# A change to a kernel

A Trainium2 kernel in Tile. Each change is traced through the code before it is run; then its result is given, and at the end why.

## The inputs

From the reference program:

~~~python
kernel_name = 'mk_gps_d4_gnn_r8_c858e6'
~~~

The reference program's inputs, by name, type and shape:

~~~text
x: float32 [1250, 512]
src: int32 [21250]
dst: int32 [21250]
edge_attr_2: float32 [21250, 2]
edge_weight: float32 [21250]
L0_gnn_Wl: float32 [3, 512, 512]
L0_gnn_bl: float32 [3, 512]
L0_gnn_Wr: float32 [3, 512, 512]
L0_gnn_br: float32 [3, 512]
L0_gnn_We: float32 [3, 2, 512]
L0_gnn_att: float32 [3, 512]
L0_gnn_b_out: float32 [3, 512]
L0_gnn_gamma: float32 [3, 512]
L0_gnn_beta: float32 [3, 512]
L0_mix_W_qkv: float32 [512, 1536]
L0_mix_W_out: float32 [512, 512]
L0_mix_b_out: float32 [512]
L0_ffn_gate_w: float32 [1, 512, 8]
L0_ffn_experts: float32 [8, 512, 512]
L1_gnn_W1: float32 [512, 1024]
L1_gnn_att_src1: float32 [4, 256]
L1_gnn_att_dst1: float32 [4, 256]
L1_gnn_b1: float32 [1024]
L1_gnn_W2: float32 [1024, 1024]
L1_gnn_att_src2: float32 [4, 256]
L1_gnn_att_dst2: float32 [4, 256]
L1_gnn_b2: float32 [1024]
L1_gnn_fcW: float32 [1024, 512]
L1_gnn_fcb: float32 [512]
L1_mix_Wq: float32 [512, 512]
L1_mix_Wk: float32 [512, 512]
L1_mix_Wv: float32 [512, 512]
L1_mix_W1: float32 [512, 512]
L1_mix_W2: float32 [512, 512]
L1_ffn_gate_w: float32 [8, 512]
L1_ffn_gate_b: float32 [8]
L1_ffn_sw1: float32 [2, 256, 512]
L1_ffn_sb1: float32 [2, 256]
L1_ffn_sw2: float32 [2, 512, 256]
L1_ffn_sb2: float32 [2, 512]
L1_ffn_rw1: float32 [8, 256, 512]
L1_ffn_rb1: float32 [8, 256]
L1_ffn_rw2: float32 [8, 512, 256]
L1_ffn_rb2: float32 [8, 512]
L2_gnn_W_bases: float32 [512, 256]
L2_gnn_W_comb: float32 [512, 32]
L2_gnn_b_comb: float32 [32]
L2_gnn_conv_bias: float32 [512]
L2_gnn_W_res: float32 [512, 512]
L2_gnn_b_res: float32 [512]
L2_gnn_gamma: float32 [512]
L2_gnn_beta: float32 [512]
L2_mix_W_qkv: float32 [1536, 512]
L2_mix_W_out: float32 [512, 512]
L2_mix_b_out: float32 [512]
L2_ffn_rc_w1: float32 [512, 512, 3]
L2_ffn_rc_b1: float32 [512]
L2_ffn_rc_w2: float32 [10, 512, 3]
L2_ffn_rc_b2: float32 [10]
L2_ffn_sh_w1: float32 [256, 512, 9]
L2_ffn_sh_b1: float32 [256]
L2_ffn_sh_w2: float32 [512, 256, 1]
L2_ffn_sh_b2: float32 [512]
L2_ffn_e_w1: float32 [10, 512, 256]
L2_ffn_e_b1: float32 [10, 256]
L2_ffn_e_w2: float32 [10, 256, 512]
L2_ffn_e_b2: float32 [10, 512]
L2_ffn_ln_g: float32 [512]
L2_ffn_ln_b: float32 [512]
L3_gnn_W: float32 [512, 512]
L3_gnn_b: float32 [512]
L3_mix_w_qkv: float32 [1536, 512]
L3_mix_w_out: float32 [512, 512]
L3_mix_b_out: float32 [512]
L3_ffn_Wg: float32 [512, 32]
L3_ffn_W1: float32 [32, 512, 512]
L3_ffn_b1: float32 [32, 512]
L3_ffn_W2: float32 [32, 512, 512]
L3_ffn_b2: float32 [32, 512]
~~~

## The kernel

This version passes the check below. Parts that the changes do not touch are left out, as marked.

~~~python
from contextlib import ExitStack
import numpy as np
import concourse.bacc as bacc
import concourse.bass as bass
import concourse.tile as tile
from concourse import mybir
from concourse.bass_utils import run_bass_kernel_spmd
F32 = mybir.dt.float32
F32R = mybir.dt.float32r
BF16 = mybir.dt.bfloat16
F16 = mybir.dt.float16
I32 = mybir.dt.int32
U32 = mybir.dt.uint32
U16 = mybir.dt.uint16
AF = mybir.ActivationFunctionType
ALU = mybir.AluOpType
AX = mybir.AxisListType
N = 1250
D = 512
NT = 10
NP = NT * 128
LAST = N - (NT - 1) * 128
E = 21250
# ... lines 24 to 29 stand in the diff
GE = 4
NG = 54
T = NG * GE
BIG = 2.0 ** 100
SLICES = ((0, 512), (512, 512), (1024, 256))
CSL = ((0, 417), (417, 417), (834, 416))
CAP = 98
def rows(t):
    return LAST if t == NT - 1 else 128
class Net:
    def __init__(self, ctx, tc, I):
        self.tc, self.nc, self.I = tc, tc.nc, I
        nc = self.nc
        self.const = ctx.enter_context(tc.tile_pool(name="const", bufs=1))
        self.dram = ctx.enter_context(
            tc.tile_pool(name="dram", bufs=1, space=bass.MemoryType.DRAM))
        self.wp = ctx.enter_context(tc.tile_pool(name="weights", bufs=4))
        self.bp = ctx.enter_context(tc.tile_pool(name="biases", bufs=5))
        self.ps = ctx.enter_context(
            tc.tile_pool(name="psum", bufs=4, space=bass.MemoryType.PSUM))
        self.sm = ctx.enter_context(tc.tile_pool(name="small", bufs=2))
# ... lines 51 to 53 left out
        self.ones = c.tile([128, 128], F32, name="ones")
        nc.vector.memset(self.ones, 1.0)
        ji = c.tile([128, 128], F32, name="iota_free")
        nc.gpsimd.iota(ji, pattern=[[1, 128]], base=0, channel_multiplier=0,
                       allow_small_or_imprecise_dtypes=True)
        self.iota = ji
        pi = c.tile([128, 1], F32, name="iota_part")
        nc.gpsimd.iota(pi, pattern=[[0, 1]], base=0, channel_multiplier=1,
                       allow_small_or_imprecise_dtypes=True)
        self.part = pi
        self.ident = c.tile([128, 128], F32, name="ident")
        nc.vector.tensor_scalar(self.ident, ji, pi, None, op0=ALU.is_equal)
        self.identb = c.tile([128, 128], BF16, name="identb")
        nc.vector.tensor_copy(self.identb, self.ident)
        self.tri = c.tile([128, 128], F32, name="tri")
        nc.vector.tensor_scalar(self.tri, ji, pi, None, op0=ALU.is_gt)
        self.pair = c.tile([128, 128], F32, name="pair")
# ... lines 71 to 76 stand in the diff
            nc.gpsimd.memset(self.heads8[0:64, f, 2 * f:2 * f + 1], 1.0)
            nc.gpsimd.memset(self.heads8[64:128, f, 2 * f + 1:2 * f + 2], 1.0)
        self.rows8 = c.tile([8, 4, 128], F32, name="rows8")
        q = self.tp([8, 4, 128])
        for f in range(4):
            nc.tensor.transpose(q[:, f, :], self.heads8[:, f, :], self.ident)
        nc.vector.tensor_copy(self.rows8, q)
        self.dummy = c.tile([128, NT], F32, name="dummy")
        nc.vector.memset(self.dummy, 0.0)
        nc.vector.tensor_scalar(self.dummy[:, NT - 1:NT], pi, float(LAST), None, op0=ALU.is_ge)
    def mm(self, shape=(128, 512), dt=F32):
        return self.ps.tile(list(shape), dt, tag="mm", name="mm")
    def tp(self, shape, dt=F32):
        return self.ps.tile(list(shape), dt, tag="tp", name="tp")
    def evac(self, out, psum):
        self._evac ^= 1
        if self._evac:
            self.nc.scalar.copy(out, psum)
        else:
            self.nc.vector.tensor_copy(out, psum)
    def weight(self, src, k, n):
        w = self.wp.tile([128, k, n], F32, tag="w", name="w")
        self.nc.sync.dma_start(w, src.rearrange("(k p) n -> p k n", p=128))
        return w
    def rowvec(self, src, n=D):
        b = self.bp.tile([128, n], F32, tag="b", name="b")
        self.nc.sync.dma_start(b, src.unsqueeze(0).to_broadcast([128, n]))
        return b
    def colvec(self, src, k):
        b = self.sm.tile([128, k], F32, tag="cv%d" % k, name="cv")
        self.nc.sync.dma_start(b, src.rearrange("(k p) -> p k", p=128))
        return b
    def transpose_tile(self, dst, src, n=4):
        p = self.tp([128, n, 128])
        for c in range(n):
            self.nc.tensor.transpose(p[:, c, :], src[:, c * 128:(c + 1) * 128], self.ident)
        self.evac(dst, p)
# ... lines 114 to 116 left out
    def nat(self, xT, w, t, k=4, n0=0, n=512):
        p = self.mm([128, n])
        for c in range(k):
            self.nc.tensor.matmul(p, lhsT=xT[:, c, t * 128:(t + 1) * 128],
                                  rhs=w[:, c, n0:n0 + n], start=c == 0, stop=c == k - 1)
        return p
    def feat(self, w, xT, f, s, n, k=4):
        p = self.mm([128, n])
        for c in range(k):
            self.nc.tensor.matmul(p, lhsT=w[:, c, f * 128:(f + 1) * 128],
                                  rhs=xT[:, c, s:s + n], start=c == 0, stop=c == k - 1)
        return p
# ... lines 129 to 143 left out
    def layernorm(self, xn, xnT=None):
# ... lines 145 to 150 left out
    def gather(self, out, table, idx):
        self.nc.gpsimd.indirect_dma_start(
            out=out, out_offset=None, in_=table,
            in_offset=bass.IndirectOffsetOnAxis(ap=idx, axis=0),
            bounds_check=table.shape[0] - 1, oob_is_err=False)
    def scatter(self, table, idx, src, group):
        i = self.nc.gpsimd.indirect_dma_start(
            out=table, out_offset=bass.IndirectOffsetOnAxis(ap=idx, axis=0),
            in_=src, in_offset=None, bounds_check=table.shape[0] - 1, oob_is_err=False)
        self.tc.add_to_no_dep_group(group, i.ins)
        self.tc.declare_no_dep(i.ins, group=group, reason="rows of one group differ")
# ... lines 162 to 165 left out
    def prepare_edges(self):
# ... lines 167 to 177 left out
        with self.tc.tile_pool(name="prep", bufs=1, side="right") as t1:
# ... lines 179 to 197 left out
            tot = t1.tile([128, NB + 2], F32, name="tot")
# ... lines 199 to 203 left out
            before = t1.tile([128, NB], F32, name="before")
            nc.vector.tensor_scalar(before, tot[:, :NB], tot[:, 0:1], -1.0, op0=ALU.subtract,
                                    op1=ALU.mult)
            ni = t1.tile([128, NB], I32, name="ni")
# ... lines 208 to 214 left out
            end = t1.tile([128, NB], F32, name="end")
# ... lines 216 to 221 left out
            oh = t1.tile([NG, NB], F32, name="oh")
# ... lines 223 to 230 left out
            place = t1.tile([NG, 1], F32, name="place")
# ... lines 232 to 324 left out
        with self.tc.tile_pool(name="sort", bufs=1) as p:
# ... lines 326 to 357 left out
            tot = p.tile([128, NB], F32, name="tot")
# ... lines 359 to 361 left out
            base = p.tile([128, NB], F32, name="base")
            nc.vector.tensor_scalar(base, start, 128.0 * GE, -1.0, op0=ALU.mult, op1=ALU.add)
            nc.vector.tensor_tensor(base, base, before, op=ALU.add)
            slot = p.tile([128, EC], F32, name="slot")
            nc.vector.tensor_scalar(slot, ge[:, NB, :], float(1 << 23), None, op0=ALU.mult)
            tmp = p.tile([128, EC], F32, name="tmp")
# ... lines 368 to 392 left out
        with self.tc.tile_pool(name="oh", bufs=2) as p, \
                self.tc.tile_pool(name="oh1", bufs=1) as p1:
            parts = p1.tile([128, T, 3, 4], BF16, name="parts")
            rest = p1.tile([128, T, 4], F32, name="rest")
# ... lines 397 to 433 left out
        with self.tc.tile_pool(name="mean", bufs=1) as p1:
            zero = p1.tile([128, RUN * 2 // 128], F32, name="zero")
# ... lines 436 to 444 left out
            cm = p1.tile([128, NT], F32, name="cm")
# ... lines 446 to 472 left out
        wide = p.tile([128, NP], F16, tag="wide", name="wide", bufs=1)
        nc.gpsimd.iota(wide, pattern=[[1, NP]], base=0, channel_multiplier=0,
                       allow_small_or_imprecise_dtypes=True)
# ... lines 476 to 484 left out
                ohs = p.tile([128, NP], BF16, tag="ohs", name="ohs", bufs=2)
# ... lines 486 to 508 left out
        with self.tc.tile_pool(name="la", bufs=1) as p, \
# ... lines 510 to 564 left out
                den = tmp.tile([8, 512], F32, tag="den", name="den", bufs=1)
# ... lines 566 to 583 left out
    def gatv2(self, cur):
        nc, I = self.nc, self.I
        W = D + 1
        with self.tc.tile_pool(name="gat", bufs=3) as p, \
# ... lines 588 to 654 left out
                def load(g):
                    xl = p.tile([128, GE, W], F32, tag="xl", name="xl", bufs=6)
                    for j in range(GE):
                        t = g * GE + j
                        self.gather(xl[:, j, :], L["tl"][:, :], self.srcI[:, t:t + 1])
                    hl = p.tile([128, 2, D], F32R, tag="hl", name="hl")
                    row = nc.sync.value_load(self.blkI[0:1, g:g + 1], min_val=0,
                                             max_val=(NB - 1) * BN)
                    nc.sync.dma_start(hl[:BN].bitcast(F32), L["tr"][bass.ds(row, BN)])
                    nc.sync.dma_start(hl[BN:].bitcast(F32), L["tr"][NB * BN:])
                    nb = p.tile([128, GE * 128], BF16, tag="nb", name="nb", bufs=4)
                    nc.sync.dma_start(nb, self.nbt[g])
                    s = p.tile([128, GE * 128], F32R, tag="oh", name="oh")
                    nc.sync.dma_start(s[BN:].bitcast(F32),
                                      self.eat[:, g * GE * 128:(g + 1) * GE * 128])
                    G[g] = {"xl": xl, "hl": hl, "nb": nb, "s": s}
# ... lines 671 to 674 left out
                    lg = p.tile([128, GE], F32, tag="lg", name="lg")
# ... lines 676 to 702 left out
                    nc.vector.tensor_tensor(d["lg"], d["lg"], d["xl"][:, :, D], op=ALU.add)
                    nc.vector.tensor_tensor(d["lg"], d["lg"], L["ae"][:, g * GE:(g + 1) * GE],
                                            op=ALU.add)
# ... lines 706 to 717 left out
                    den = p.tile([128, 1], F32, tag="den", name="den", bufs=4)
# ... lines 719 to 770 left out
            def finish(L, k, nxt):
                gb = []
# ... lines 773 to 825 left out
    def layer0_attn(self):
        nc, I = self.nc, self.I
        with self.tc.tile_pool(name="l0", bufs=1) as p:
            xn = p.tile([128, NT, D], F32, name="xn")
            with self.tc.tile_pool(name="edge", bufs=1, side="right") as pe:
                self.edge_pool = pe
                self.prepare_edges()
                with self.tc.tile_pool(name="l0t", bufs=1) as pt:
                    xnT = pt.tile([128, 4, NP], F32, name="xnT")
# ... lines 835 to 845 left out
            self.gatv2(xn)
# ... lines 847 to 859 left out
    def layer0_ffn(self):
        nc, I = self.nc, self.I
        M = N // 8
        RM = NP // 8
        buf = self.dram.tile([8 * RM, D], F32, name="l0moe_in")
        obuf = self.dram.tile([8 * RM, D], F32, name="l0moe_out")
        with self.tc.tile_pool(name="l0f", bufs=1) as p, \
                self.tc.tile_pool(name="l0ft", bufs=2) as tmp:
            g1 = ExitStack()
            pg = g1.enter_context(self.tc.tile_pool(name="l0g", bufs=1))
            xn = p.tile([128, NT, D], F32, name="xn")
            xnT = p.tile([128, 4, NP], F32, name="xnT")
            zero = pg.tile([128, D], F32, name="zero")
# ... lines 873 to 878 stand in the diff
            K = pg.tile([128, NT, 8], F32, name="K")
            nc.vector.memset(K[:, NT - 1, :], 0.0)
            for t in range(NT):
                r = rows(t)
                g = self.nat(xnT, gw, t, n=8)
                nc.vector.tensor_scalar(K[:r, t, :], g[:r], 1e-10, None, op0=ALU.max)
            for it in range(8):
                tot = self.tp([128, NT * 8])
                nc.tensor.matmul(tot, lhsT=self.ones, rhs=K.rearrange("p t e -> p (t e)"),
                                 start=True, stop=True)
                cs = tmp.tile([128, 8], F32, tag="cs", name="cs")
                nc.vector.tensor_reduce(cs, tot.rearrange("p (t e) -> p e t", e=8), AX.X, ALU.add)
                nc.vector.reciprocal(cs, cs)
                nc.vector.tensor_tensor(K, K, cs.unsqueeze(1).to_broadcast([128, NT, 8]),
                                        op=ALU.mult)
                rs = tmp.tile([128, NT], F32, tag="rsum", name="rsum")
                nc.vector.tensor_reduce(rs, K, AX.X, ALU.add)
                nc.vector.tensor_tensor(rs, rs, self.dummy, op=ALU.add)
                nc.vector.reciprocal(rs, rs)
                nc.vector.tensor_tensor(K, K, rs.unsqueeze(2).to_broadcast([128, NT, 8]),
                                        op=ALU.mult)
            KT = pg.tile([8, NP], F32, name="KT")
            for t in range(NT):
                q = self.tp([8, 128])
                nc.tensor.transpose(q, K[:, t, :], self.ident)
                self.evac(KT[:, t * 128:(t + 1) * 128], q)
            work = [KT[:, :N]]
            for i in range(2):
                w = pg.tile([8, N], F32, name="work%d" % i)
                work.append(w)
            cur = 0
            for i in range(0, M, 8):
                m8 = tmp.tile([8, 8], F32, tag="m8", name="m8")
# ... lines 912 to 924 left out
            base = pg.tile([8, 1], F32, name="base")
# ... lines 926 to 941 left out
            place = p.tile([128, NT, 2], F32, name="place")
# ... lines 943 to 955 left out
            putI = p.tile([128, NT, 2], I32, name="putI")
            nc.vector.tensor_copy(putI, place)
            nc.vector.tensor_scalar(place, place, float(8 * RM - 1), None, op0=ALU.min)
            getI = p.tile([128, NT, 2], I32, name="getI")
# ... lines 960 to 992 left out
    def add_scaled(self, t, psum, gate):
        r = rows(t)
        x = self.x[:r, t, :]
        self.nc.vector.scalar_tensor_tensor(x, psum[:r], gate[:r], x, op0=ALU.mult, op1=ALU.add)
    def global_attention(self, xn, xnT, steps):
        nc, I = self.nc, self.I
        with self.tc.tile_pool(name="ga", bufs=3) as big, \
# ... lines 1000 to 1069 left out
        nc, I = self.nc, self.I
        with self.tc.tile_pool(name="al", bufs=2) as p, \
# ... lines 1072 to 1095 left out
        with self.tc.tile_pool(name="lc", bufs=3) as p:
# ... lines 1097 to 1100 left out
                neg = p.tile([128, NP], BF16, tag="neg", name="neg")
# ... lines 1102 to 1108 left out
            neg = p.tile([128, NP], BF16, tag="neg", name="neg", bufs=3)
# ... lines 1110 to 1116 left out
        nc.vector.scalar_tensor_tensor(top, top, 0.2, top, op0=ALU.mult, op1=ALU.max)
# ... lines 1118 to 1122 left out
        nc, I = self.nc, self.I
        names = ["L1_gnn_%s%d" % (n, layer) for n in ("W", "att_src", "att_dst", "b")]
        with self.tc.tile_pool(name="gd", bufs=2) as p, \
# ... lines 1126 to 1133 left out
                top = p.tile([128, NT], F32, tag="top", name="top")
# ... lines 1135 to 1172 left out
    def layer1_attn(self):
        nc, I = self.nc, self.I
        h1 = self.dram.tile([1024, NP], F32, name="h1")
        ntab = self.dram.tile([NP, NP], BF16, name="ntab")
        with ExitStack() as late:
            with self.tc.tile_pool(name="l1a", bufs=1) as p:
                xnT = p.tile([128, 4, NP], F32, name="xnT")
                with self.tc.tile_pool(name="l1b", bufs=1) as pb:
                    xn = pb.tile([128, NT, D], F32, name="xn")
# ... lines 1182 to 1187 left out
                pg = late.enter_context(self.tc.tile_pool(name="l1g", bufs=1, side="right"))
# ... lines 1189 to 1192 left out
                with self.tc.tile_pool(name="l1c", bufs=3) as po:
# ... lines 1194 to 1199 left out
            with self.tc.tile_pool(name="l1d", bufs=1) as p, \
                    self.tc.tile_pool(name="l1e", bufs=2) as po:
                hT = p.tile([128, 8, NP], F32, name="hT")
# ... lines 1203 to 1218 left out
                self.gat_dense(hT, 8, 2, C, ntab, project)
    def top2(self, p, v):
        nc = self.nc
        n = v.shape[1]
        m8 = p.tile([128, 8], F32, tag="m8", name="m8")
        nc.vector.max(m8, v)
        i8 = p.tile([128, 8], U32, tag="i8", name="i8")
        nc.vector.max_index(i8, m8, v)
        f8 = p.tile([128, 8], F32, tag="f8", name="f8")
        nc.vector.tensor_copy(f8, i8)
        oh = []
        for j in range(2):
            o = p.tile([128, n], F32, tag="oh%d" % j, name="oh")
            nc.vector.tensor_scalar(o, self.iota[:, :n], f8[:, j:j + 1], None, op0=ALU.is_equal)
            oh.append(o)
        return m8, f8, oh
    def softmax(self, p, psum, n, bias=None):
        nc = self.nc
        e = p.tile([128, n], F32, tag="sme", name="sme")
        if bias is not None:
            nc.vector.tensor_tensor(e, psum, bias, op=ALU.add)
        else:
            nc.vector.tensor_copy(e, psum)
        m = p.tile([128, 1], F32, tag="smm", name="smm")
        nc.vector.tensor_reduce(m, e, AX.X, ALU.max)
        nc.vector.tensor_scalar(m, m, -1.0, None, op0=ALU.mult)
        z = p.tile([128, 1], F32, tag="smz", name="smz")
        nc.scalar.activation(e, e, AF.Exp, bias=m, accum_out=z)
# ... lines 1247 to 1252 stand in the diff
                self.tc.tile_pool(name="l1ft", bufs=2) as tmp:
            xn = p.tile([128, NT, D], F32, name="xn")
            xnT = p.tile([128, 4, NP], F32, name="xnT")
            self.layernorm(xn, xnT)
# ... lines 1257 to 1281 stand in the diff
                                             AF.Gelu, bias=b[:, f:f + 1])
                return hT
            hs, ws = [], []
            for i in range(2):
                hs.append(hidden(I["L1_ffn_sw1T"][i], I["L1_ffn_sb1"][i]))
                ws.append(self.weight(I["L1_ffn_sw2T"][i], 2, D))
            for t in range(NT):
                ts = slice(t * 128, (t + 1) * 128)
                y = self.mm()
                for i in range(2):
                    for f in range(2):
                        nc.tensor.matmul(y, lhsT=hs[i][:, f, ts], rhs=ws[i][:, f, :],
# ... lines 1294 to 1304 stand in the diff
            xnT = p.tile([128, 4, NP], F32, name="xnT")
            with self.tc.tile_pool(name="l2n", bufs=1) as pn:
                xn = pn.tile([128, NT, D], F32, name="xn")
                self.layernorm(xn, xnT)
            self.linear_attention(
                xnT, I["L2_mix_W_qkvT"], I["L2_mix_W_outT"], I["L2_mix_b_out"], 1.0,
                lambda o, d: nc.vector.tensor_scalar(o, d, 1e-4, None, op0=ALU.max))
            with self.tc.tile_pool(name="egc", bufs=2) as tmp, \
                    self.tc.tile_pool(name="egc1", bufs=1) as p1:
# ... lines 1314 to 1317 left out
                nc.vector.reciprocal(dinv, dinv)
                wb = self.weight(I["L2_gnn_W_bases"], 4, 256)
                wc = self.weight(I["L2_gnn_W_comb"], 4, 32)
                wr = self.weight(I["L2_gnn_W_res"], 4, D)
                bc = self.rowvec(I["L2_gnn_b_comb"], 32)
                b1 = self.rowvec(I["L2_gnn_conv_bias"])
# ... lines 1324 to 1326 left out
                for t in range(NT):
                    nc.vector.tensor_scalar(bases[:, t, :], self.nat(xnT, wb, t, n=256),
                                            dinv[:, t:t + 1], None, op0=ALU.mult)
                    nc.vector.tensor_tensor(comb[:, t, :], self.nat(xnT, wc, t, n=32), bc,
                                            op=ALU.add)
                out = p1.tile([128, NT, D], F32, name="out")
                for t in range(NT):
                    o = out[:, t, :]
                    nc.vector.tensor_tensor(o, self.nat(xnT, wr, t), b1, op=ALU.add)
# ... lines 1336 to 1359 left out
    def layer2_ffn(self):
        nc, I = self.nc, self.I
        with self.tc.tile_pool(name="l2f", bufs=1) as p:
# ... lines 1363 to 1366 left out
            xT = xp[:, :, 4:4 + NP]
            self.layernorm(z, xT)
# ... lines 1369 to 1375 left out
            nc.vector.memset(sh[:, :, N:], 0.0)
            lgT = p.tile([10, NP], F32, name="lgT")
            nc.vector.memset(lgT[:, N:], 0.0)
            with self.tc.tile_pool(name="l2c", bufs=2) as cp, \
                    self.tc.tile_pool(name="l2c1", bufs=1) as cp1:
                b1 = self.colvec(I["L2_ffn_rc_b1"], 4)
                rc = cp1.tile([128, 4, N + 2], F32, name="rc")
                nc.vector.memset(rc[:, :, 0:1], 0.0)
                nc.vector.memset(rc[:, :, N + 1:], 0.0)
                for f in range(4):
                    w = cp.tile([128, 12, 128], F32, tag="cw", name="cw")
                    nc.sync.dma_start(w, I["L2_ffn_rc_w1p"][f])
                    for s, n in CSL:
                        y = self.mm([128, n])
                        conv(y, w, xp, 3, 3, s, n)
                        nc.scalar.activation(rc[:, f, 1 + s:1 + s + n], y, AF.Gelu,
                                             bias=b1[:, f:f + 1])
                w = cp1.tile([128, 12, 10], F32, name="rw2")
                nc.sync.dma_start(w, I["L2_ffn_rc_w2p"])
                rb2 = cp1.tile([10, 1], F32, name="rb2")
                nc.sync.dma_start(rb2, I["L2_ffn_rc_b2"].unsqueeze(1))
                for s, n in CSL:
# ... lines 1398 to 1403 stand in the diff
                    nc.sync.dma_start(w, I["L2_ffn_sh_w1p"][f])
                    for s, n in CSL:
# ... lines 1406 to 1414 stand in the diff
            ws = self.weight(I["L2_ffn_sh_w2T"], 2, D)
# ... lines 1416 to 1466 stand in the diff
                for t in range(NT):
                    c = z[:, t, :]
                    nc.vector.tensor_scalar(c, c, mv[:, t, 0:1], rs[:, t:t + 1],
                                            op0=ALU.subtract, op1=ALU.mult)
                    nc.gpsimd.tensor_tensor(c, c, ga, op=ALU.mult)
                    nc.gpsimd.tensor_tensor(c, c, be, op=ALU.add)
                    self.add_to_x(t, c)
    def layer3_attn(self):
        nc, I = self.nc, self.I
        with self.tc.tile_pool(name="l3", bufs=1) as p:
            xnT = p.tile([128, 4, NP], F32, name="xnT")
            with self.tc.tile_pool(name="l3n", bufs=1) as pn:
                xn = pn.tile([128, NT, D], F32, name="xn")
                self.layernorm(xn, xnT)
            th = self.dram.tile([NP, D], F32, name="gcn_h")
            H = self.dram.tile([NP, D], F32, name="gcn_sum")
            with self.tc.tile_pool(name="gcn", bufs=2) as tmp:
# ... lines 1484 to 1490 left out
                nc.vector.reciprocal(dinv, dinv)
                nc.vector.tensor_tensor(dinv, dinv, pos, op=ALU.mult)
                w = self.weight(I["L3_gnn_W"], 4, D)
                for t in range(NT):
                    o = tmp.tile([128, D], F32, tag="o", name="o")
                    nc.vector.tensor_scalar(o, self.nat(xnT, w, t), dinv[:, t:t + 1], None,
# ... lines 1497 to 1503 left out
                for g in range(NG):
                    next(steps, None)
                    y = self.tp([128, D])
                    for j in range(GE):
# ... lines 1508 to 1510 left out
                        oh = tmp.tile([128, 128], F32, tag="oh", name="oh", bufs=4)
# ... lines 1512 to 1522 left out
            with self.tc.tile_pool(name="gcno", bufs=3) as tmp:
# ... lines 1524 to 1530 left out
    def layer3_ffn(self):
        nc, I = self.nc, self.I
        NE, ROWS = 32, 32 * CAP
        buf = self.dram.tile([ROWS, D], F32, name="moe_in")
        obuf = self.dram.tile([ROWS, D], F32, name="moe_out")
        with self.tc.tile_pool(name="l3f", bufs=1) as p, \
                self.tc.tile_pool(name="l3ft", bufs=3) as tmp:
            zero = p.tile([128, ROWS * D // 1024], F32, name="zero")
            nc.gpsimd.memset(zero, 0.0)
            flat = buf.rearrange("(a r) d -> a (r d)", a=8)
            for a in range(8):
                nc.scalar.dma_start(flat[a].rearrange("(p b) -> p b", p=128), zero)
            xn = p.tile([128, NT, D], F32, name="xn")
# ... lines 1544 to 1546 left out
            with self.tc.tile_pool(name="l3r", bufs=1) as pr:
                xnT = pr.tile([128, 4, NP], F32, name="xnT")
# ... lines 1549 to 1552 left out
                for t in range(NT):
                    pb = self.softmax(tmp, self.nat(xnT, wg, t, n=NE), NE)
                    m8, f8, oh = self.top2(tmp, pb)
# ... lines 1556 to 1560 left out
                    both = tmp.tile([128, NE], F32, tag="both", name="both")
                    nc.vector.tensor_tensor(both, oh[0], oh[1], op=ALU.add)
                    rank = self.tp([128, NE])
# ... lines 1564 to 1583 left out
            b1 = p.tile([128, NE, 4], F32, name="b1")
            nc.sync.dma_start(b1, I["L3_ffn_b1p"])
            for e in range(NE):
                w1 = self.weight(I["L3_ffn_W1"][e], 4, D)
                w2 = self.weight(I["L3_ffn_W2"][e], 4, D)
                b2 = self.rowvec(I["L3_ffn_b2"][e])
                er = slice(e * CAP, (e + 1) * CAP)
                xe = tmp.tile([CAP, D], F32, tag="xe", name="xe")
                nc.sync.dma_start(xe, buf[er, :])
                xT = tmp.tile([128, 4, CAP], F32, tag="xT", name="xT")
# ... lines 1594 to 1598 left out
                hT = tmp.tile([128, 4, CAP], F32, tag="hT", name="hT")
                for f in range(4):
                    nc.scalar.activation(hT[:, f, :], self.feat(w1, xT, f, 0, CAP), AF.Relu,
                                         bias=b1[:, e, f:f + 1])
# ... lines 1603 to 1616 left out
            nc.vector.tensor_tensor(w0, w0, some.unsqueeze(2).to_broadcast([128, NT, 2]),
                                    op=ALU.mult)
            for t in range(NT):
                self.add_scaled(t, xn[:, t, :], none[:, t:t + 1])
                for j in range(2):
                    g = tmp.tile([128, D], F32, tag="g", name="g", bufs=4)
                    self.gather(g, obuf[:, :], destI[:, t, j:j + 1])
                    self.add_scaled(t, g, w0[:, t, j:j + 1])
def layout(inputs):
    a = {k: np.asarray(v) for k, v in inputs.items()}
    n = 128 * EC
    src, dst = np.zeros(n, np.int32), np.full(n, 4096, np.int32)
    src[:E], dst[:E] = a.pop("src"), a.pop("dst")
    src[E:E2] = dst[E:E2] = np.arange(N)
    edata = np.zeros((n, 4), np.float32)
    edata[:E, 0:2] = a.pop("edge_attr_2")
    edata[:E, 2] = 1.0
    edata[:E, 3] = a.pop("edge_weight")
    edata[E:E2, 3] = 1.0
    a["src2"], a["dst2"] = src.reshape(128, EC), dst.reshape(128, EC)
    a["edata"] = edata.reshape(128, EC, 4)
    bits = np.zeros((E + RUN + 1, 6), np.int32)
    bits[:E, 0], bits[:E, 1] = src[:E], dst[:E]
    bits[:E, 2:6] = edata[:E].view(np.int32)
    a["etab"] = bits
    dst1 = np.full(128 * ED + 1, 4096, np.int32)
    dst1[:E] = dst[:E]
    a["dst1"], a["dst1n"] = dst1[:-1].reshape(128, ED), dst1[1:].reshape(128, ED)
    for name in ("L1_mix_Wq", "L1_mix_Wk", "L1_mix_Wv", "L1_mix_W1", "L1_mix_W2",
# ... lines 1646 to 1651 stand in the diff
                          .transpose(2, 3, 1, 0).reshape(128, 12, 10))
    a["L2_ffn_sh_w1p"] = (a.pop("L2_ffn_sh_w1").reshape(2, 128, 4, 128, 9)
                          .transpose(0, 3, 4, 2, 1).reshape(2, 128, 36, 128))
    a["L2_ffn_sh_w2T"] = a.pop("L2_ffn_sh_w2")[:, :, 0].T
    a["L3_ffn_b1p"] = a.pop("L3_ffn_b1").reshape(32, 4, 128).transpose(2, 0, 1)
    return {k: np.ascontiguousarray(v) for k, v in a.items()}
def kernel(**inputs):
    arrays = layout(inputs)
    nc = bacc.Bacc("TRN2", target_bir_lowering=False, num_devices=1)
    I = {k: nc.dram_tensor(k, v.shape, mybir.dt.from_np(v.dtype), kind="ExternalInput").ap()
         for k, v in arrays.items()}
    out = nc.dram_tensor("out", (N, D), F32, kind="ExternalOutput").ap()
    with tile.TileContext(nc) as tc, ExitStack() as ctx:
# ... lines 1665 to 1668 left out
        net.count_pool = net.count_ctx.enter_context(
            tc.tile_pool(name="count", bufs=1, side="right"))
# ... lines 1671 to 1680 left out
~~~

## The check

Each version is built for the chip and then run in the instruction-level simulator with its race detector on. The run must end, and the outputs must be finite and agree with the reference within bounds. A version can fail by a data race, a semaphore race, a deadlock, NaN or inf, wrong values, a read of memory that it has not written, or a refusal by the build. The simulator fills memory that was never written with NaN and refuses most reads of bytes that still belong to an earlier tile. Tile gives a tile its slot at its first write; tiles of one tag take their slots in the order in which the code first writes them, while other ready work may be reordered; a deadlock over slots is found when the kernel is built.

## Change 1, to the kernel above

~~~diff
--- before.py
+++ after.py
@@ -24,6 +24,7 @@
 E2 = E + N
 EC = 176
 ED = 168
+RT = 29
 RUN = 512
 BN = 120
 NB = 11
@@ -71,6 +72,8 @@
         nc.vector.memset(self.pair, 0.0)
         nc.vector.memset(self.pair[0:64, 0:64], 1.0)
         nc.vector.memset(self.pair[64:128, 64:128], 1.0)
+        self.rin = self.dram.tile([RT * 128, D], F32, name="routed_in")
+        self.rout = self.dram.tile([RT * 128, D], F32, name="routed_out")
         self.heads8 = c.tile([128, 4, 8], F32, name="heads8")
         nc.gpsimd.memset(self.heads8, 0.0)
         for f in range(4):
@@ -873,6 +876,8 @@
             nc.gpsimd.memset(zero, 0.0)
             for t in range(NT):
                 nc.scalar.dma_start(buf[t * 128:(t + 1) * 128, :], zero)
+            for t in range(RT):
+                nc.scalar.dma_start(self.rin[t * 128:(t + 1) * 128, :], zero)
             self.layernorm(xn, xnT)
             gw = pg.tile([128, 4, 8], F32, name="gw")
             nc.sync.dma_start(gw, I["L0_ffn_gate_w"][0].rearrange("(k p) n -> p k n", p=128))
@@ -1247,6 +1252,128 @@
         nc.vector.reciprocal(z, z)
         nc.vector.tensor_scalar(e, e, z, None, op0=ALU.mult)
         return e
+    def top2_all(self, p, v):
+        nc = self.nc
+        n = v.shape[2]
+        back = p.tile([128, n], F32, name="back")
+        nc.vector.tensor_scalar(back, self.iota[:, :n], -1.0, float(n), op0=ALU.mult,
+                                op1=ALU.add)
+        def wide(x):
+            return x.unsqueeze(2).to_broadcast([128, NT, n])
+        ms, ohs = [], []
+        for j in range(2):
+            m = p.tile([128, NT], F32, name="top%d" % j)
+            nc.vector.tensor_reduce(m, v, AX.X, ALU.max)
+            c = p.tile([128, NT, n], F32, name="cand%d" % j)
+            nc.vector.tensor_tensor(c, v, wide(m), op=ALU.is_equal)
+            nc.vector.tensor_tensor(c, c, back.unsqueeze(1).to_broadcast([128, NT, n]),
+                                    op=ALU.mult)
+            cm = p.tile([128, NT], F32, name="candm%d" % j)
+            nc.vector.tensor_reduce(cm, c, AX.X, ALU.max)
+            oh = p.tile([128, NT, n], F32, name="oh%d" % j)
+            nc.vector.tensor_tensor(oh, c, wide(cm), op=ALU.is_equal)
+            ms.append(m)
+            ohs.append(oh)
+            if j == 0:
+                rest = p.tile([128, NT, n], F32, name="rest")
+                nc.vector.scalar_tensor_tensor(rest, oh, -BIG, v, op0=ALU.mult, op1=ALU.add)
+                v = rest
+        return ms, ohs
+    def route(self, p, ohs, rows_in):
+        nc = self.nc
+        n = ohs[0].shape[2]
+        both = p.tile([128, NT, n], F32, name="both")
+        nc.vector.tensor_tensor(both, ohs[0], ohs[1], op=ALU.add)
+        real = p.tile([128, NT], F32, name="real")
+        nc.vector.tensor_scalar(real, self.dummy, -1.0, 1.0, op0=ALU.mult, op1=ALU.add)
+        nc.vector.tensor_tensor(both, both, real.unsqueeze(2).to_broadcast([128, NT, n]),
+                                op=ALU.mult)
+        flat = both.rearrange("p t e -> p (t e)")
+        rank = self.tp([128, NT, n])
+        nc.tensor.matmul(rank.rearrange("p t e -> p (t e)"), lhsT=self.tri, rhs=flat,
+                         start=True, stop=True)
+        tot = self.tp([128, NT, n])
+        nc.tensor.matmul(tot.rearrange("p t e -> p (t e)"), lhsT=self.ones, rhs=flat,
+                         start=True, stop=True)
+        pre = p.tile([128, NT + 1, n], F32, name="pre")
+        nc.vector.memset(pre[:, 0, :], 0.0)
+        for t in range(NT):
+            nc.vector.tensor_tensor(pre[:, t + 1, :], pre[:, t, :], tot[:, t, :], op=ALU.add)
+        ni = p.tile([128, n], I32, name="ni")
+        nc.vector.tensor_copy(ni, pre[:, NT, :])
+        nc.vector.tensor_scalar(ni, ni, 127, None, op0=ALU.add)
+        nc.vector.tensor_scalar(ni, ni, 7, None, op0=ALU.arith_shift_right)
+        tiles = p.tile([128, n], F32, name="tiles")
+        nc.vector.tensor_copy(tiles, ni)
+        end = p.tile([128, n], F32, name="end")
+        nc.vector.tensor_tensor_scan(end, self.ones[:, :n], tiles, 0.0, op0=ALU.mult,
+                                     op1=ALU.add)
+        start = p.tile([128, n], F32, name="start")
+        nc.vector.tensor_tensor(start, end, tiles, op=ALU.subtract)
+        base = p.tile([128, n], F32, name="base")
+        nc.vector.tensor_scalar(base, start, 128.0, None, op0=ALU.mult)
+        place = p.tile([128, NT, n], F32, name="place")
+        nc.vector.tensor_tensor(place, pre[:, :NT, :], rank, op=ALU.add)
+        nc.vector.tensor_tensor(place, place, base.unsqueeze(1).to_broadcast([128, NT, n]),
+                                op=ALU.add)
+        slot = p.tile([128, NT, 2], F32, name="slot")
+        prod = p.tile([128, NT, n], F32, name="prod")
+        for j in range(2):
+            nc.vector.tensor_tensor(prod, place, ohs[j], op=ALU.mult)
+            nc.vector.tensor_reduce(slot[:, :, j], prod, AX.X, ALU.add)
+        nc.vector.scalar_tensor_tensor(slot, self.dummy.unsqueeze(2).to_broadcast([128, NT, 2]),
+                                       65536.0, slot, op0=ALU.mult, op1=ALU.add)
+        putI = p.tile([128, NT, 2], I32, name="putI")
+        nc.vector.tensor_copy(putI, slot)
+        nc.vector.tensor_scalar(slot, slot, float(RT * 128 - 1), None, op0=ALU.min)
+        getI = p.tile([128, NT, 2], I32, name="getI")
+        nc.vector.tensor_copy(getI, slot)
+        for t in range(NT):
+            for j in range(2):
+                self.scatter(self.rin, putI[:, t, j:j + 1], rows_in[:, t, :], "routed")
+        expert = p.tile([1, RT], F32, name="expert")
+        nc.vector.memset(expert, 0.0)
+        for e in range(1, n):
+            nc.vector.scalar_tensor_tensor(expert, self.iota[:1, :RT], start[:1, e:e + 1],
+                                           expert, op0=ALU.is_ge, op1=ALU.add)
+        rowI = p.tile([1, RT], I32, name="rowI")
+        nc.vector.tensor_scalar(expert, expert, 128.0, None, op0=ALU.mult)
+        nc.vector.tensor_copy(rowI, expert)
+        return rowI, getI
+    def experts(self, table, n, rowI, act):
+        nc = self.nc
+        ntiles = (2 * N + n * 127) // 128
+        with self.tc.tile_pool(name="ex", bufs=2) as p, \
+                self.tc.manual_schedule(engines={mybir.EngineType.SP}):
+            def load(i):
+                xe = p.tile([128, D], F32, tag="xe", name="xe", bufs=4)
+                nc.sync.dma_start(xe, self.rin[i * 128:(i + 1) * 128, :])
+                row = nc.sync.value_load(rowI[0:1, i:i + 1], min_val=0, max_val=(n - 1) * 128)
+                w = p.tile([128, 2050], F32, tag="w", name="w", bufs=4)
+                nc.sync.dma_start(w, table[bass.ds(row, 128), :])
+                return xe, w
+            ahead = [load(i) for i in range(3)]
+            for i in range(ntiles):
+                xe, w = ahead.pop(0)
+                if i + 3 < ntiles:
+                    ahead.append(load(i + 3))
+                xT = p.tile([128, 4, 128], F32, tag="xT", name="xT")
+                self.transpose_tile(xT, xe)
+                hT = p.tile([128, 2, 128], F32, tag="hT", name="hT")
+                for f in range(2):
+                    y = self.mm([128, 128])
+                    for c in range(4):
+                        nc.tensor.matmul(y, lhsT=w[:, c * 256 + f * 128:c * 256 + f * 128 + 128],
+                                         rhs=xT[:, c, :], start=c == 0, stop=c == 3)
+                    act(p, hT[:, f, :], y, w[:, 2048 + f:2049 + f])
+                y = self.mm()
+                for f in range(2):
+                    nc.tensor.matmul(y, lhsT=hT[:, f, :],
+                                     rhs=w[:, 1024 + f * 512:1536 + f * 512],
+                                     start=f == 0, stop=f == 1)
+                o = p.tile([128, D], F32, tag="o", name="o")
+                self.evac(o, y)
+                nc.scalar.dma_start(self.rout[i * 128:(i + 1) * 128, :], o)
     def layer1_ffn(self):
         nc, I = self.nc, self.I
         with self.tc.tile_pool(name="l1f", bufs=1) as p, \
@@ -1257,25 +1384,46 @@
             gw = p.tile([128, 4, 8], F32, name="gw")
             nc.sync.dma_start(gw, I["L1_ffn_gate_wT"].rearrange("(k p) n -> p k n", p=128))
             gb = self.rowvec(I["L1_ffn_gate_b"], 8)
-            cw = p.tile([128, NT, 8], F32, name="cw")
-            cwT = p.tile([10, NP], F32, name="cwT")
-            nc.vector.memset(cwT, 1.0)
             b2 = p.tile([10, D], F32, name="b2")
             nc.sync.dma_start(b2[:8, :], I["L1_ffn_rb2"])
             nc.sync.dma_start(b2[8:10, :], I["L1_ffn_sb2"])
-            for t in range(NT):
-                pr = self.softmax(tmp, self.nat(xnT, gw, t, n=8), 8, gb)
-                m8, f8, oh = self.top2(tmp, pr)
-                nc.vector.tensor_scalar(cw[:, t, :], oh[0], m8[:, 0:1], None, op0=ALU.mult)
-                nc.vector.scalar_tensor_tensor(cw[:, t, :], oh[1], m8[:, 1:2], cw[:, t, :],
-                                               op0=ALU.mult, op1=ALU.add)
-                q = self.tp([8, 128])
-                nc.tensor.transpose(q, cw[:, t, :], self.ident)
-                self.evac(cwT[:8, t * 128:(t + 1) * 128], q)
+            lg = self.tp([128, NT, 8])
+            for t in range(NT):
+                for c in range(4):
+                    nc.tensor.matmul(lg[:, t, :], lhsT=xnT[:, c, t * 128:(t + 1) * 128],
+                                     rhs=gw[:, c, :], start=c == 0, stop=c == 3)
+            pr = p.tile([128, NT, 8], F32, name="pr")
+            nc.vector.tensor_tensor(pr, lg, gb.unsqueeze(1).to_broadcast([128, NT, 8]),
+                                    op=ALU.add)
+            m = p.tile([128, NT], F32, name="m")
+            nc.vector.tensor_reduce(m, pr, AX.X, ALU.max)
+            nc.vector.tensor_tensor(pr, pr, m.unsqueeze(2).to_broadcast([128, NT, 8]),
+                                    op=ALU.subtract)
+            nc.scalar.activation(pr, pr, AF.Exp)
+            nc.vector.tensor_reduce(m, pr, AX.X, ALU.add)
+            nc.vector.reciprocal(m, m)
+            nc.vector.tensor_tensor(pr, pr, m.unsqueeze(2).to_broadcast([128, NT, 8]),
+                                    op=ALU.mult)
+            ms, ohs = self.top2_all(p, pr)
+            rowI, getI = self.route(p, ohs, xn)
+            cw = p.tile([128, NT, 8], F32, name="cw")
+            nc.vector.tensor_tensor(cw, ohs[0], ms[0].unsqueeze(2).to_broadcast([128, NT, 8]),
+                                    op=ALU.mult)
+            nc.vector.tensor_tensor(pr, ohs[1], ms[1].unsqueeze(2).to_broadcast([128, NT, 8]),
+                                    op=ALU.mult)
+            nc.vector.tensor_tensor(cw, cw, pr, op=ALU.add)
+            cwT = p.tile([10, NP], F32, name="cwT")
+            nc.vector.memset(cwT, 1.0)
+            for s, n in SLICES:
+                q = self.tp([8, n])
+                for i in range(n // 128):
+                    nc.tensor.transpose(q[:, i * 128:(i + 1) * 128], cw[:, s // 128 + i, :],
+                                        self.ident)
+                self.evac(cwT[:8, s:s + n], q)
             def hidden(w1, b1):
                 w = self.weight(w1, 4, 256)
                 b = self.colvec(b1, 2)
-                hT = tmp.tile([128, 2, NP], F32, tag="hT", name="hT", bufs=3)
+                hT = tmp.tile([128, 2, NP], F32, tag="hT", name="hT")
                 for f in range(2):
                     for s, n in SLICES:
                         nc.scalar.activation(hT[:, f, s:s + n], self.feat(w, xnT, f, s, n),
@@ -1294,11 +1442,13 @@
                                          start=i + f == 0, stop=False)
                 nc.tensor.matmul(y, lhsT=cwT[:, ts], rhs=b2, start=False, stop=True)
                 self.add_to_x(t, y)
-            for e in range(8):
-                hT = hidden(I["L1_ffn_rw1T"][e], I["L1_ffn_rb1"][e])
-                w = self.weight(I["L1_ffn_rw2T"][e], 2, D)
-                for t in range(NT):
-                    self.add_scaled(t, self.nat(hT, w, t, k=2), cw[:, t, e:e + 1])
+            self.experts(I["L1_ffn_table"], 8, rowI,
+                         lambda p, h, y, b: nc.scalar.activation(h, y, AF.Gelu, bias=b))
+            for t in range(NT):
+                for j in range(2):
+                    g = tmp.tile([128, D], F32, tag="g", name="g", bufs=4)
+                    self.gather(g, self.rout[:, :], getI[:, t, j:j + 1])
+                    self.add_scaled(t, g, ms[j][:, t:t + 1])
     def layer2_attn(self):
         nc, I = self.nc, self.I
         with self.tc.tile_pool(name="l2", bufs=1) as p:
@@ -1398,6 +1548,36 @@
                     y = self.mm([10, n])
                     conv(y, w, rc, 3, 0, s, n)
                     nc.vector.tensor_scalar(lgT[:, s:s + n], y, rb2, None, op0=ALU.add)
+                q = self.tp([128, NT, 10])
+                for t in range(NT):
+                    nc.tensor.transpose(q[:, t, :], lgT[:, t * 128:(t + 1) * 128],
+                                        self.ident[:10, :10])
+                lg = p.tile([128, NT, 10], F32, name="lg")
+                nc.vector.tensor_copy(lg, q)
+                ms, ohs = self.top2_all(p, lg)
+                rowI, getI = self.route(p, ohs, z)
+                ev = p.tile([128, NT, 2], F32, name="ev")
+                nc.vector.memset(ev[:, :, 0], 1.0)
+                nc.vector.tensor_tensor(ev[:, :, 1], ms[1], ms[0], op=ALU.subtract)
+                nc.scalar.activation(ev[:, :, 1], ev[:, :, 1], AF.Exp)
+                den = p.tile([128, NT], F32, name="den")
+                nc.vector.tensor_scalar(den, ev[:, :, 1], 1.0, None, op0=ALU.add)
+                nc.vector.reciprocal(den, den)
+                nc.vector.tensor_tensor(ev, ev, den.unsqueeze(2).to_broadcast([128, NT, 2]),
+                                        op=ALU.mult)
+                for j in range(2):
+                    nc.vector.tensor_tensor(ohs[j], ohs[j],
+                                            ev[:, :, j:j + 1].to_broadcast([128, NT, 10]),
+                                            op=ALU.mult)
+                nc.vector.tensor_tensor(lg, ohs[0], ohs[1], op=ALU.add)
+                gT = p.tile([11, NP], F32, name="gT")
+                nc.vector.memset(gT, 1.0)
+                for s, n in SLICES:
+                    q = self.tp([10, n])
+                    for i in range(n // 128):
+                        nc.tensor.transpose(q[:, i * 128:(i + 1) * 128], lg[:, s // 128 + i, :],
+                                            self.ident)
+                    self.evac(gT[:10, s:s + n], q)
                 sb1 = self.colvec(I["L2_ffn_sh_b1"], 2)
                 for f in range(2):
                     w = cp.tile([128, 36, 128], F32, tag="cw", name="cw")
@@ -1406,9 +1586,6 @@
                         y = self.mm([128, n])
                         conv(y, w, xp, 9, 0, s, n)
                         nc.scalar.activation(sh[:, f, s:s + n], y, AF.Silu, bias=sb1[:, f:f + 1])
-            gates = p.tile([128, NT, 10], F32, name="gates")
-            gT = p.tile([11, NP], F32, name="gT")
-            nc.vector.memset(gT, 1.0)
             b2 = p.tile([11, D], F32, name="b2")
             nc.sync.dma_start(b2[:10, :], I["L2_ffn_e_b2"])
             nc.sync.dma_start(b2[10:11, :], I["L2_ffn_sh_b2"].unsqueeze(0))
@@ -1416,51 +1593,26 @@
             with self.tc.tile_pool(name="l2ft", bufs=2) as tmp:
                 for t in range(NT):
                     ts = slice(t * 128, (t + 1) * 128)
-                    q = self.tp([128, 10])
-                    nc.tensor.transpose(q, lgT[:, ts], self.ident[:10, :10])
-                    lg = tmp.tile([128, 10], F32, tag="lg", name="lg")
-                    nc.vector.tensor_copy(lg, q)
-                    m8, f8, oh = self.top2(tmp, lg)
-                    neg = tmp.tile([128, 1], F32, tag="neg", name="neg")
-                    nc.vector.tensor_scalar(neg, m8[:, 0:1], -1.0, None, op0=ALU.mult)
-                    ev = tmp.tile([128, 2], F32, tag="ev", name="ev")
-                    tot = tmp.tile([128, 1], F32, tag="tot", name="tot")
-                    nc.scalar.activation(ev, m8[:, 0:2], AF.Exp, bias=neg, accum_out=tot)
-                    nc.vector.reciprocal(tot, tot)
-                    nc.vector.tensor_scalar(ev, ev, tot, None, op0=ALU.mult)
-                    nc.vector.tensor_scalar(gates[:, t, :], oh[0], ev[:, 0:1], None, op0=ALU.mult)
-                    nc.vector.scalar_tensor_tensor(gates[:, t, :], oh[1], ev[:, 1:2],
-                                                   gates[:, t, :], op0=ALU.mult,
-                                                   op1=ALU.add)
-                    q = self.tp([10, 128])
-                    nc.tensor.transpose(q, gates[:, t, :], self.ident)
-                    self.evac(gT[:10, ts], q)
                     y = self.mm()
                     for f in range(2):
                         nc.tensor.matmul(y, lhsT=sh[:, f, ts], rhs=ws[:, f, :],
                                          start=f == 0, stop=False)
                     nc.tensor.matmul(y, lhsT=gT[:, ts], rhs=b2, start=False, stop=True)
                     nc.vector.tensor_tensor(z[:, t, :], z[:, t, :], y, op=ALU.add)
-                for e in range(10):
-                    w1 = self.weight(I["L2_ffn_e_w1"][e], 4, 256)
-                    b1 = self.colvec(I["L2_ffn_e_b1"][e], 2)
-                    w2 = self.weight(I["L2_ffn_e_w2"][e], 2, D)
-                    hT = tmp.tile([128, 2, NP], F32, tag="hT", name="hT")
-                    for f in range(2):
-                        for s, n in SLICES:
-                            y = self.feat(w1, xT, f, s, n)
-                            m = tmp.tile([128, 512], F32, tag="m", name="m")
-                            r = tmp.tile([128, 512], F32, tag="r", name="r")
-                            nc.vector.tensor_scalar(m[:, :n], y, b1[:, f:f + 1], 0.0,
-                                                    op0=ALU.add, op1=ALU.min)
-                            nc.scalar.activation(r[:, :n], y, AF.Relu, bias=b1[:, f:f + 1])
-                            nc.scalar.activation(m[:, :n], m[:, :n], AF.Exp)
-                            nc.vector.scalar_tensor_tensor(hT[:, f, s:s + n], m[:, :n], -1.0,
-                                                           r[:, :n], op0=ALU.add, op1=ALU.add)
-                    for t in range(NT):
-                        nc.vector.scalar_tensor_tensor(z[:, t, :], self.nat(hT, w2, t, k=2),
-                                                       gates[:, t, e:e + 1], z[:, t, :],
-                                                       op0=ALU.mult, op1=ALU.add)
+                def elu(ep, h, y, b):
+                    m = ep.tile([128, 128], F32, tag="m", name="m")
+                    nc.vector.tensor_scalar(m, y, b, 0.0, op0=ALU.add, op1=ALU.min)
+                    r = ep.tile([128, 128], F32, tag="r", name="r")
+                    nc.scalar.activation(r, y, AF.Relu, bias=b)
+                    nc.scalar.activation(m, m, AF.Exp)
+                    nc.vector.scalar_tensor_tensor(h, m, -1.0, r, op0=ALU.add, op1=ALU.add)
+                self.experts(I["L2_ffn_table"], 10, rowI, elu)
+                for t in range(NT):
+                    for j in range(2):
+                        g = tmp.tile([128, D], F32, tag="g", name="g", bufs=4)
+                        self.gather(g, self.rout[:, :], getI[:, t, j:j + 1])
+                        nc.vector.scalar_tensor_tensor(z[:, t, :], g, ev[:, t, j:j + 1],
+                                                       z[:, t, :], op0=ALU.mult, op1=ALU.add)
                 ga = self.rowvec(I["L2_ffn_ln_g"])
                 be = self.rowvec(I["L2_ffn_ln_b"])
                 mv, rs = self.stats(z)
@@ -1646,6 +1798,14 @@
                  "L1_ffn_gate_w", "L1_ffn_sw1", "L1_ffn_sw2", "L1_ffn_rw1", "L1_ffn_rw2",
                  "L2_mix_W_qkv", "L2_mix_W_out", "L3_mix_w_qkv", "L3_mix_w_out"):
         a[name + "T"] = np.swapaxes(a.pop(name), -1, -2)
+    def table(w1, b1, w2):
+        n = len(w1)
+        rows = [w1.reshape(n, 4, 128, 256).transpose(0, 2, 1, 3).reshape(n, 128, 1024),
+                w2.reshape(n, 2, 128, D).transpose(0, 2, 1, 3).reshape(n, 128, 1024),
+                b1.reshape(n, 2, 128).transpose(0, 2, 1)]
+        return np.concatenate(rows, 2).reshape(n * 128, 2050)
+    a["L1_ffn_table"] = table(a.pop("L1_ffn_rw1T"), a.pop("L1_ffn_rb1"), a.pop("L1_ffn_rw2T"))
+    a["L2_ffn_table"] = table(a.pop("L2_ffn_e_w1"), a.pop("L2_ffn_e_b1"), a.pop("L2_ffn_e_w2"))
     a["L2_ffn_rc_w1p"] = (a.pop("L2_ffn_rc_w1").reshape(4, 128, 4, 128, 3)
                           .transpose(0, 3, 4, 2, 1).reshape(4, 128, 12, 128))
     a["L2_ffn_rc_w2p"] = (a.pop("L2_ffn_rc_w2").reshape(10, 4, 128, 3)
~~~

### Trace

1. The diff, hunk by hunk:
 - `RT = 29` is new.
 - `__init__` adds two DRAM tiles, `rin` and `rout`, each 29*128 = 3712 rows.
 - `layer0_ffn` zeroes `rin`.
 - New functions are `top2_all`, `route` and `experts` (pool `ex`; tags `xe`, `w`, `xT`, `hT`, `o`; SP in manual order).
 - `layer1_ffn` gets batched gating, `hT` falls from 3 bufs to 2, and the dense expert loop becomes `experts` plus gathers.
 - `layer2_ffn` gets the same, with gating moved inside the `l2c` pools.
 - `layout` builds two packed tables.

2. PSUM shapes. `lg = self.tp([128, NT, 8])` is 80 fp32, or 320 bytes; the layer-2 `q` is 100 fp32; `self.tp([8, n])` reaches 512 fp32, exactly one bank. Do the ten groups in `lg` damage each other with `start=c == 0`? Group t finishes its four matmuls before group t+1 starts. The Trainium skill's PSUM page states that a first matmul clears bits over the bank but leaves the data, and that matmuls complete in program order. Finished columns keep their sums, so this closes.

3. `top2_all`. For a pad row in layer 2, `lgT[:, N:]` is 0, so all ten logits tie. Then `c` equals `back`, that is 10, 9, ..., 1; `cm` is 10 and the one-hot marks index 0 only. Non-candidates hold 0, and `cm` is at least 1, so no extra match occurs. `rest` subtracts 2^100 from one entry, which stays finite. The names carry `%d`, so the two passes have separate storage.

4. `route`. `tri` has 1 where free index exceeds partition, so the `tri` matmul counts earlier rows in the tile, and `pre[:, t]` adds earlier tiles. `place = pre + rank` has one PSUM operand, which VectorE allows. `real` removes pads from the counts. `ni` is (count+127)>>7, and the scan against ones gives inclusive tile ends. With counts 300, 0, 200, tiles are 3, 0, 2 and starts 0, 3, 3. `expert` for tile 3 counts both starts and gives expert 2, skipping the empty one. The largest row is (n-1)*128, inside `max_val`, and `bass.ds(row, 128)` stays in the table.

5. Tile counts. Layer 1: (2500 + 8*127)//128 = 3516//128 = 27. Layer 2: (2500 + 1270)//128 = 3770//128 = 29. Both bound the sum of the ceilings, so every real slot lies in a computed tile. The two layers fill different amounts of the 29-tile buffers; step 9 follows that.

6. Scatter and `rin`. Pad slots get 65536 added, beyond the bound of 3711, and `oob_is_err=False` drops them. The unused rows were zeroed in layer 0, and in layer 2 they hold zeros or finite layer-1 rows. Are layer-2 scatters unordered against layer-1 scatters, sharing group `"routed"`? Layer-1 loads of `rin` need the first scatters, and the second scatters must follow those loads. Layer-1 scatters touch only rows below 3456, all of which are loaded, so the order exists through the loads.

7. `experts` slots. Three loads are ahead; at i = 0 load 3 takes the fourth slot, at i = 1 load 4 takes slot 0, whose reader, tile 0's compute, was emitted before. In the middle, load(i+3) waits on tile i-1 only; at the last trips no load is issued. SP therefore never waits on a later SP instruction, and no cycle appears. `w[:, c*256 + f*128 ...]` matches `transpose(0, 2, 1, 3)`; `1024 + f*512` matches the second block; column `2048 + f` is the bias. These agree with the host packing.

8. Space and live tiles. `hs` holds two `hT` tiles and two bufs exist; four weights are held in four bufs. In layer 1 the sizes that can be formed are about 52.7 KB for `l1f`, 28.7 KB for `l1ft`, 51.2 KB for `ex`, and about 69 KB for `x`, weights, biases and constants, near 202 KB of about 208 KiB. Some constants are left out, so the total cannot be formed. In layer 2, allocating from `p` inside the `l2c` pools resembles `layer0_ffn`, which takes `xn` from `p` after opening `l0g`; nothing printed refuses it.

9. Who writes every `rout` row before the layer-1 gathers? The only writer is `nc.scalar.dma_start(self.rout[i * 128:(i + 1) * 128, :], o)`. In layer 1 i runs 0 to 26, so rows 0 to 3455 are written. No line zeroes `rout`; the layer-0 loop names `self.rin` only. The indices are `nc.vector.tensor_scalar(slot, slot, float(RT * 128 - 1), None, op0=ALU.min)`. For the last tile LAST = 1250 - 1152 = 98, so `dummy` is 1 on partitions 98 to 127 and their slots are clamped to 3711. At t = 9, both j, `self.gather(g, self.rout[:, :], getI[:, t, j:j + 1])` covers all 128 partitions, and 30 of them read row 3711. The index passes `bounds_check` of 3711, so it is not skipped.

10. Does anything hide that read? Row 3711 is in tile 28, which only layer 2 writes, later. `add_scaled` uses `psum[:r]` with r = 98, so those rows of `g` never enter `x`; the outputs would stay finite. The read itself still happens on each of the two gathers, and the check counts a read of unwritten memory as a failure. Layer 0's clamp differs: 8*RM - 1 = 1279 is the end of its own `obuf`. In layer 2 tile 28 is written, so the same clamp is harmless there.

11. Remaining: the layer-2 pair weights 1 and exp(m1-m0), divided by their sum, match the earlier softmax; `gT` row 10 stays 1 for the shared bias; `ms` gates are finite. Scatter reads of `z` precede its later update through the tracked access.

12. Weighing: ordering, slots and values hold in the printed lines. The certain irregular access, on every schedule, is the layer-1 gather of `rout` row 3711, never written by then. It should be met first, with the reservation that its bytes are discarded before any arithmetic; the unformed space total is a lesser risk. The forecast is a read of unwritten memory.

Verdict before the run: it reads memory that it has not written, or goes out of bounds (chance of passing: 35 in 100).

### Result

The version produced NaN or inf.

~~~text
NonfiniteError: routed_out_90 has 15360 nan elements, 23.4375% of the runs that the gather moves
~~~

## Trying a fix

Step 9 found it: 15360 NaN elements are 30 rows of 512 in `routed_out_90`, and 30 of 128 is 23.4375%, the pad partitions sent to row 3711. The clamp in `route` must end at the last row that `experts` writes for its own `n`.

~~~diff
--- before.py
+++ after.py
@@ -1326,5 +1326,6 @@
         putI = p.tile([128, NT, 2], I32, name="putI")
         nc.vector.tensor_copy(putI, slot)
-        nc.vector.tensor_scalar(slot, slot, float(RT * 128 - 1), None, op0=ALU.min)
+        last = (2 * N + n * 127) // 128 * 128 - 1
+        nc.vector.tensor_scalar(slot, slot, float(last), None, op0=ALU.min)
         getI = p.tile([128, NT, 2], I32, name="getI")
         nc.vector.tensor_copy(getI, slot)
~~~

With `n` 8 the clamp is 3455, in tile 26, which `experts` computes from finite `rin` rows and table weights; with `n` 10 it stays 3711. Real slots lie below both limits, and `putI` is copied before the clamp, so pads are still dropped by the scatter. No space or instruction is added. The remaining risk is a fault in layer 2 or 3 that the early stop hid, such as a wrong value or a race. Chance of passing: 84 in 100.

The patched version passed the check.

The run confirms that the lower clamp removes the NaN read and that no second fault appears in this check; the patched version was not run on a chip. The patch cures the fault: pads now fetch row 3455 in layer 1, which `experts` writes, and layer 2 keeps 3711. It gives up no overlap and no part of the change. No other printed line shows the same slip.

## Why change 1 failed

The deciding rule comes from the check: memory that was never written is NaN, and the simulator judges the rows that a gather moves, whether or not later code uses them. Before the change, layer 1 had no such gather: the dense loop passed the PSUM result of `self.nat(hT, w, t, k=2)` straight to `add_scaled`.

On a chip the fetched row would be discarded, since `add_scaled` takes `psum[:r]` and `gate[:r]` with r = 98, so by the code only the checker objects (not run).

The trace in hindsight. The cause was reached, and the outcome was named as a read of unwritten memory where the run reported it as NaN in the gather's source. Steps 9 and 10 decided it, and both hold. Step 10's reservation that the bytes are discarded is right for the output, and the result settles that the check objects all the same. Step 8's space total rested on left-out lines, and the patched version, which keeps those tiles, shows that it builds.

To carry over. When dummy indices are clamped to a row of a buffer, check that this row has been written before the first gather that reads it, even if the fetched values are dropped later. Look closely where one buffer serves calls that fill different numbers of tiles.
